# A change to a kernel

A Trainium2 kernel in raw Bass. Each change is traced through the code before it is run; then its result is given, and at the end why.

## The inputs

From the reference program:

~~~python
kernel_name = 'mk_rec_standalone_d1_rec_r8_160dc5'
~~~

The reference program's inputs, by name, type and shape:

~~~text
r_items: int32 [512, 50]
r_inputs: int32 [512, 50]
r_alias_inputs: int32 [512, 50]
L0_rec_item_features: float32 [12501, 128]
L0_rec_adj_row: int32 [150000]
L0_rec_adj_col: int32 [150000]
L0_rec_adj_val: float32 [150000]
L0_rec_emb: float32 [12501, 128]
L0_rec_w_1: float32 [256, 128]
L0_rec_w_2: float32 [128, 1]
L0_rec_glu1_w: float32 [128, 128]
L0_rec_glu1_b: float32 [128]
L0_rec_glu2_w: float32 [128, 128]
~~~

## The kernel

This version passes the check below. Parts that the changes do not touch are left out, as marked.

~~~python
from contextlib import ExitStack
import concourse.bass as bass
from concourse import mybir
ALU = mybir.AluOpType
ACT = mybir.ActivationFunctionType
AX_X = mybir.AxisListType.X
F32 = mybir.dt.float32
BF16 = mybir.dt.bfloat16
I32 = mybir.dt.int32
P = 128
W_K = 12.0
EPS = 1e-12
LAYERS = 2
def ge(eng, sem, value):
    if isinstance(value, int) and value <= 0:
        return
    eng.wait_ge(sem, value)
def recommender_program(nc, items, inputs, alias, features, adj_row, adj_col, adj_val, emb,
                        w_1, w_2, glu1_w, glu1_b, glu2_w, out):
    B, L = items.shape
    N, D = emb.shape
    E = adj_row.shape[0]
    BT = B // P
    BUCKET = 256
    NB = -(-N // BUCKET)
    ROWS = NB * BUCKET
    COLS = E // P
    TAIL = E - COLS * P
    C = 8
    SG = 8
    GR = -(-(COLS + 1) // (C * SG))
    R = 4
    NK = -(-(SG * C * P + NB * (R - 1)) // (R * P))
    LC = NK * R
    ECOLS = (GR * SG + 2) * C
    T = 24
    NT = -(-((E + GR * NB * (R - 1) + NB * (P - 1)) // P) // T) * T
    NST = NT // T
    Q = 4
    FAR = float(2 ** 20)
    SR, PR = 8, 4
    assert NST % 2 == 0 and SG % Q == 0 and D == P and 0 < TAIL < P and T % SR == 0 and SR % PR == 0
    LOOP = 2 * min(NST // 2 - 1, L // 2, NB // 2)
    LG = 4
    NG = -(-L // LG)
    PART = -(-NB // NG)
    NS = -(-N // 512)
    REM = N - (NS - 1) * 512
    TW = -(-NT // 3)
    with ExitStack() as ctx:
        def sb(name, shape, dt=F32):
            return ctx.enter_context(nc.sbuf_tensor(name, shape, dt))
        def sem(name):
            return ctx.enter_context(nc.semaphore(name))
        slots = nc.dram_tensor("sorted_edges", [NT * P // R, 2 * R], F32).ap()
        table1 = nc.dram_tensor("table1", [ROWS, D], F32).ap()
        combined = nc.dram_tensor("combined", [ROWS, D], F32).ap()
        acc = sb("acc", [P, ROWS])
# ... lines 59 to 61 left out
        def carve(base, words, dt=F32):
            v = base[:, at[0]:at[0] + words]
            at[0] += words
            return v if dt == F32 else v.bitcast(dt)
# ... lines 66 to 99 left out
        nh1 = carve(big, L * P)
        xT = carve(big, 2 * LG * P).rearrange("p (s n) -> p s n", s=2)
        ysum = carve(big, 2 * LG * P).rearrange("p (s n) -> p s n", s=2)
        nh2 = carve(big, 2 * LG * P).rearrange("p (s n) -> p s n", s=2)
        hsum = carve(big, 4 * D).rearrange("p (s d) -> p s d", s=4)
        hrow = carve(big, D)
        hsT = carve(big, P)
        bias2 = carve(big, P)
        beta = carve(big, L)
        sess = carve(big, 4 * D).rearrange("p (s d) -> p s d", s=4)
        selT = carve(big, P)
        junk = carve(big, D)
        rown = carve(big, 8)
        assert at[0] <= ROWS
        seq = ring[:, :].rearrange("p (h l d) -> p h l d", h=2, l=L)
        stage = sb("stage", [P, 4 * 512 * 2])
        ostage = stage[:, :].rearrange("p (s n) -> p s n", s=4)
        gnr = sb("gnr", [P, 2, 2, D])
        ident = sb("ident", [P, P])
# ... lines 119 to 127 left out
        sqj = sb("sqj", [P, 2, D])
        tot = sb("tot", [P, NB])
        ginv2 = sb("ginv2", [P, 2 * NB])
# ... lines 131 to 171 left out
        ssq = sb("ssq", [P, 2 * NB])
        ginv = sb("ginv", [P, 2 * NB])
        w1a = sb("w1a", [D, D])
        w1b = sb("w1b", [D, D])
# ... lines 176 to 178 left out
        g1T = sb("g1T", [D, D])
        g2T = sb("g2T", [D, D])
        b1c = sb("b1c", [D, 1])
# ... lines 182 to 184 left out
        bank = [ctx.enter_context(nc.psum_tensor(f"bank{i}", [P, 512], F32)) for i in range(8)]
        def octv(b):
            return bank[b][:, 0:NB * C].rearrange("p (b t) -> p b t", t=C)
# ... lines 188 to 194 left out
        s_v = sem("s_v")
# ... lines 196 to 239 left out
        s_ssq = sem("s_ssq")
# ... lines 241 to 246 left out
        s_nrm = sem("s_nrm")
        s_gi = sem("s_gi")
# ... lines 249 to 252 left out
        s_sq = s_g[0:2 * NG]
        s_x = sem("s_x")
        s_xc = sem("s_xc")
        s_hs = sem("s_hs")
        s_hT = sem("s_hT")
        s_z = sem("s_z")
        s_th = sem("s_th")
        s_hsc = sem("s_hsc")
        s_p2 = sem("s_p2")
        s_b2 = sem("s_b2")
        s_y = sem("s_y")
        s_ya = sem("s_ya")
        s_sg = sem("s_sg")
        s_bt = sem("s_bt")
        s_bm = sem("s_bm")
        s_ss = sem("s_ss")
        s_sn = sem("s_sn")
        s_sT = sem("s_sT")
        s_sTc = sem("s_sTc")
        s_sc = sem("s_sc")
        s_sca = sem("s_sca")
        s_scv = sem("s_scv")
        s_out = [sem(f"s_out{i}") for i in range(4)]
        block = ctx.enter_context(nc.Block())
        GRP = 7
# ... lines 278 to 285 left out
        def _(sp):
            sp.wait_ge(s_init, 3)
            for n, (dst, src) in enumerate(((e_row, adj_row), (e_col, adj_col), (e_val, adj_val))):
                sp.dma_start(dst[:, 0:COLS], src[0:COLS * P].rearrange("(p t) -> p t", t=COLS)).then_inc(s_edge, 16)
                sp.dma_start(dst[0:TAIL, COLS:COLS + 1],
                             src[COLS * P:E].rearrange("(p t) -> p t", t=1)).then_inc(s_edge, 16)
            sp.wait_ge(s_cst, 1)
            sp.dma_start(slots.rearrange("(p x) w -> p (x w)", p=P), acc[:, 0:NT * 2]).then_inc(s_zero, 16)
            sp.wait_ge(s_free, GR + 2)
            lines = slots.rearrange("(j x) w -> j (x w)", x=P // R)
            full = NT // P
            sp.dma_start(big[:, 0:full * 2 * P].rearrange("p (m w) -> p m w", m=full),
                         lines[0:full * P, :].rearrange("(m p) w -> p m w", p=P)).then_inc(s_meta, 16)
            sp.dma_start(big[0:NT - full * P, full * 2 * P:(full + 1) * 2 * P], lines[full * P:NT, :]
                         ).then_inc(s_meta, 16)
            for r in range(NB // GRP):
                sp.wait_ge(s_t1a, (GRP * (r + 1) + 1) // 2)
                sp.wait_ge(s_t1v, (GRP * (r + 1)) // 2)
                a, b = 2 * GRP * r, 2 * GRP * (r + 1)
                sp.dma_start(tab[0][:, a:b, :], big_rows[:, a:b, :]).then_inc(s_t1w, 16)
            sp.wait_ge(s_t1w, 16 * (NB // GRP))
            sp.dma_start(big_rows[:, 0:emb_full, :],
                         emb[0:emb_full * P, :].rearrange("(g p) d -> p g d", p=P)).then_inc(s_eld, 16)
            sp.wait_ge(s_fz, 1)
            sp.dma_start(big_rows[0:emb_rest, emb_full, :], emb[emb_full * P:N, :]).then_inc(s_eld, 16)
            sp.wait_ge(s_ec, NB)
            sp.dma_start(big_rows[0:emb_rest, emb_full, :], features[emb_full * P:N, :]).then_inc(s_fld, 16)
            sp.dma_start(big_rows[:, 0:emb_full, :],
                         features[0:emb_full * P, :].rearrange("(g p) d -> p g d", p=P)).then_inc(s_fld, 16)
            for r in range(NB // GRP):
                sp.wait_ge(s_cmb, GRP * (r + 1))
                a, b = 2 * GRP * r, 2 * GRP * (r + 1)
                sp.dma_start(tab[1][:, a:b, :], ring_rows[:, a:b, :]).then_inc(s_cw, 16)
            for bt in range(BT):
                for q in range(-(-NS // 2)):
                    m = (-(-NS // 2)) * bt + q
                    sp.wait_ge(s_sca, m + 1)
                    if 2 * q + 1 < NS:
                        sp.wait_ge(s_scv, (NS // 2) * bt + q + 1)
                    a, b = 1024 * q, min(1024 * q + 1024, N)
                    sp.dma_start(out[bt * P:(bt + 1) * P, a:b], ostage[:, m % 4, 0:b - a]).then_inc(s_out[m % 4], 16)
            total = (-(-NS // 2)) * BT
            for i in range(4):
                sp.wait_ge(s_out[i], 16 * ((total - i + 3) // 4))
# ... lines 330 to 357 left out
            def opened(n, waits):
                pool.wait_ge(s_gate, n + 1)
                for s, v in waits:
                    ge(pool, s, v)
                pool.tensor_tensor(gate[:, 0:1], gate[:, 1:2], gate[:, 1:2], ALU.add).then_inc(s_gate, 1)
# ... lines 363 to 373 left out
            def gather_step(layer, source, c, h):
                opened(GR + NST * layer + c, [(s_mr, NST * layer + c + 1)] +
                       ([(s_mm, NT * layer + T * (c - 1))] if not (isinstance(c, int) and c < 2) else []))
                for u in range(T):
                    s = h * T + u
                    pool.indirect_dma_start(msg[:, s, :], None, source,
                                            bass.IndirectOffsetOnAxis(cring[:, s:s + 1], 0)).then_inc(s_g[s], 16)
# ... lines 381 to 399 left out
        def _(act):
# ... lines 401 to 410 left out
            act.copy(g1T[:, :], bank[5][:, 0:D]).then_inc(s_wTc, 1)
            act.copy(g2T[:, :], bank[5][:, D:2 * D]).then_inc(s_wTc, 1)
            act.copy(eT[:, :], bank[5][:, 2 * D:2 * D + L]).then_inc(s_wTc, 1)
            act.wait_ge(s_pos, 1)
            act.copy(posb[:, :], bank[6][:, 0:L]).then_inc(s_posc, 1)
            def evacuate():
                act.copy(moved[:, :, :].rearrange("p c w -> p w c"),
                         bank[4][:, 0:2 * LC].rearrange("p (w c) -> p w c", w=2)).then_inc(s_gev, 1)
# ... lines 419 to 437 left out
            for m in range(-(-NT // P)):
                w = min(P, NT - P * m)
                act.wait_ge(s_mtr, m + 1)
                act.copy(m_val[:, m * P:m * P + w], bank[2 + m % 2][:, 0:w]).then_inc(s_mta, 1)
            for g in range(0, NB, 2):
                act.wait_ge(s_t1, g + 1)
                act.copy(big[:, 2 * D * g:2 * D * (g + 1)], bank[5][:, 0:2 * D]).then_inc(s_t1a, 1)
            act.wait_ge(s_eld, 32)
            def emb_rows(c, h):
                act.wait_ge(s_eT, c + 1)
                act.copy(idle[:, h:h + 1], ones[:, 0:1])
                act.copy(gnr[:, h, :, :], big_rows[:, bass.ds(2 * c, 2), :]).then_inc(s_ec, 1)
            with act.Fori(0, LOOP // 2) as i:
                for h in range(2):
# ... lines 452 to 454 left out
            for g in range(NB):
                act.wait_ge(s_t2, g + 1)
                act.copy(acc[:, 2 * D * g:2 * D * (g + 1)], bank[5 + g % 2][:, 0:2 * D]).then_inc(s_g2r, 1)
            act.wait_ge(s_g2r, NB)
            for g in range(NB):
                for q in range(2):
                    ge(act, s_ssq, 2 * g + q - 1)
                    act.activation(sqj[:, q, :], acc[:, (2 * g + q) * D:(2 * g + q + 1) * D], ACT.Square,
                                   scale=1.0 / (LAYERS + 1), accum_out=ssq[:, 2 * g + q:2 * g + q + 1]).then_inc(s_ssq, 1)
            act.wait_ge(s_ssq, 2 * NB)
            act.activation(ginv[:, :], ssq[:, :], ACT.Sqrt).then_inc(s_nrm, 1)
            def normalise(k):
                if k == 0:
                    act.wait_ge(s_gi, 3)
                for g in range(PART * k, min(NB, PART * (k + 1))):
                    ge(act, s_gnT, g - 1)
                    for q in range(2):
                        last = act.activation(gnr[:, g % 2, q, :], acc[:, (2 * g + q) * D:(2 * g + q + 1) * D], ACT.Copy,
                                              scale=ginv2[:, 2 * g + q:2 * g + q + 1])
                    last.then_inc(s_gn, 1)
            def tanh_step(bt, k):
                m, w = NG * bt + k, min(LG, L - LG * k)
                act.wait_ge(s_z, m + 1)
                ge(act, s_y, NG * (bt - 1) + k + 1)
                for j in range(w):
                    l = LG * k + j
                    last = act.activation(nh1[:, l * P:(l + 1) * P], bank[2 + m % 2][:, j * P:(j + 1) * P],
                                          ACT.Tanh, bias=posb[:, L - 1 - l:L - l])
                last.then_inc(s_th, 1)
            def read_in(bt, k):
                if bt == BT:
                    return
                m, w = NG * bt + k, min(LG, L - LG * k)
                if k < NG:
                    act.wait_ge(s_x, m + 1)
                    ge(act, s_z, m - 1)
                    act.copy(xT[:, m % 2, 0:w * P], bank[m % 2][:, 0:w * P]).then_inc(s_xc, 1)
                if k:
                    tanh_step(bt, k - 1)
            for k in range(NG + 1):
                read_in(0, k)
                normalise(k)
            for bt in range(BT):
                act.wait_ge(s_hT, bt + 1)
                act.copy(hsT[:, :], bank[4][:, P:2 * P]).then_inc(s_hsc, 1)
                for k in range(NG):
                    m, w = NG * bt + k, min(LG, L - LG * k)
                    act.wait_ge(s_ya, m + 1)
                    ge(act, s_bt, m - 1)
                    act.activation(nh2[:, m % 2, 0:w * P], ysum[:, m % 2, 0:w * P], ACT.Sigmoid).then_inc(s_sg, 1)
                    if k % 4 == 3:
                        read_in(bt + 1, k // 4)
                act.wait_ge(s_sn, 5 * bt + 1)
                act.activation(rown[:, 1:2], rown[:, 0:1], ACT.Sqrt).then_inc(s_sn, 1)
                for n in range(NS):
                    if n % 2:
                        if NG // 4 + n // 2 <= NG:
                            read_in(bt + 1, NG // 4 + n // 2)
                        continue
                    m = (-(-NS // 2)) * bt + n // 2
                    w = 512 if n < NS - 1 else REM
                    act.wait_ge(s_sc, NS * bt + n + 1)
                    ge(act, s_out[m % 4], 16 * (m // 4))
                    act.copy(ostage[:, m % 4, 0:w], bank[5][:, 0:w]).then_inc(s_sca, 1)
        @block.vector
        def _(dve):
# ... lines 521 to 528 left out
            def link(ins):
                chain[0] += 1
                ins.then_inc(s_v, 1)
                dve.wait_ge(s_v, chain[0])
            dve.wait_ge(s_edge, 96)
            dve.wait_ge(s_init, 5)
# ... lines 535 to 538 left out
            with dve.Fori(0, GR) as g:
# ... lines 540 to 544 left out
                dve.wait_ge(s_h, SG * (g + 1) + Q)
                dve.tensor_copy(gcnt[:, bass.ds(g, 1), :], bank[4][:, 0:NB].unsqueeze(1)).then_inc(s_red, 1)
            dve.wait_ge(s_red, GR + 1)
            link(dve.tensor_scalar(gpad_i[:, :, :], gcnt[:, :, :], float(R - 1), None, ALU.add))
# ... lines 549 to 585 left out
            def build(n, h):
                dve.tensor_tensor(oh[:, h, :, :], iota_bc[:, :, :],
                                  bkt[:, bass.ds(n * C, C)].unsqueeze(1).broadcast_to([P, NB, C]),
                                  ALU.is_equal).then_inc(s_oh, 1)
            def hot_columns(n, r):
                dve.wait_ge(s_val, C * n + 1)
                dve.tensor_tensor(hot_c[:, r, :, :], iota_c[:, :, :],
                                  place_c[:, r % 2, :].unsqueeze(1).broadcast_to([P, LC, C]), ALU.is_equal).then_inc(s_hc, 1)
            def hot_partitions(n, r, part):
                t = slice(part * C // 2, (part + 1) * C // 2)
                if part == 0:
                    dve.wait_ge(s_pm, n + 1)
                dve.tensor_tensor(at_p[:, r, t, :], iota_p[:, :].unsqueeze(1).broadcast_to([P, C // 2, P]),
                                  place_p[:, r % 2, t].unsqueeze(2).broadcast_to([P, C // 2, P]),
                                  ALU.is_equal).then_inc(s_hp, 1)
# ... lines 601 to 626 left out
            def targets(g, part):
                if part == 0:
                    dve.tensor_copy(dsnow[:, :], dscol[:, bass.ds(g, 1)])
                    dve.tensor_scalar(begun[0:NB + 1, :], block_at[0:NB + 1, :], lscol[:, bass.ds(g, 1)], None,
                                      ALU.is_ge).then_inc(s_bg, 1)
                else:
                    dve.wait_ge(s_dst, g + 1)
                    dve.wait_ge(s_free, g + 2)
                    dve.tensor_tensor(block_to[:, :], bank[7][:, 0:NK], block_id[:, :], ALU.add).then_inc(s_to, 1)
# ... lines 636 to 664 left out
            def fetch(c, h, layer):
                dve.tensor_copy(mlo[:, h * T:(h + 1) * T], m_lo[:, bass.ds(c * T, T)])
                dve.tensor_copy(mval[:, h * T:(h + 1) * T], m_val[:, bass.ds(c * T, T)])
                dve.tensor_copy(cring[:, h * T:(h + 1) * T], m_col[:, bass.ds(c * T, T)]).then_inc(s_mr, 1)
            def one_hot(u):
                dve.tensor_scalar(onehot[:, u % SR, :], iota_r[:, :], mlo[:, u:u + 1], mval[:, u:u + 1],
                                  ALU.is_equal, ALU.mult).then_inc(s_S, 1)
            def session_inputs():
                dve.wait_ge(s_sess, 48)
                dve.tensor_copy(al_f[:, :, :], al_i[:, :, :])
                link(dve.tensor_copy(it_f[:, :, :], it_i[:, :, :]))
                link(dve.tensor_scalar(it_n[:, :, :], it_f[:, :, :], 0.0, float(N), ALU.is_lt, ALU.mult))
                link(dve.tensor_tensor(it_f[:, :, :], it_f[:, :, :], it_n[:, :, :], ALU.add))
                link(dve.tensor_scalar(it_n[:, :, :], it_f[:, :, :], 0.0, float(N - 1), ALU.max, ALU.min))
                link(dve.tensor_scalar(mask[:, :, :], in_i[:, :, :], 0.0, None, ALU.not_equal))
                link(dve.tensor_reduce(mcnt[:, :], mask[:, :, :], AX_X, ALU.add))
                link(dve.reciprocal(mrec[:, :], mcnt[:, :]))
                for bt in range(BT):
                    link(dve.tensor_scalar(maskn[:, bt, :], mask[:, bt, :], mrec[:, bt:bt + 1], None, ALU.mult))
            def session_rows(l, v):
                dve.wait_ge(s_v, v + l)
                for bt in range(BT):
                    last = dve.scalar_tensor_tensor(junkl[:, bt, :], iota_l[:, :], al_f[:, bt, bass.ds(l, 1)],
                                                    it_n[:, bt, :], ALU.is_equal, ALU.mult,
                                                    accum_out=sidf[:, bass.ds(l, 1), bt])
                last.then_inc(s_v, 1)
            def add_embeddings(c, h):
                dve.wait_ge(s_eT, c + 3)
                dve.wait_ge(s_acc, NT + T * (c + 1) + 1)
                dve.tensor_tensor(acc[:, bass.ds(2 * D * c, 2 * D)], acc[:, bass.ds(2 * D * c, 2 * D)],
                                  bank[5 + h][:, 0:2 * D], ALU.add).then_inc(s_ea, 1)
            def round_step(layer, c, h, last=False):
                if not last:
                    fetch(c + 1, 1 - h, layer)
                for u in range(T):
                    j = NT * layer + T * c + u
                    dve.wait_ge(s_mm, j + 1)
                    if not last or u + SR < T:
                        if u + SR == T:
                            dve.wait_ge(s_mr, NST * layer + c + 2)
                        one_hot((h * T + u + SR) % (2 * T))
                    off = dve.value_load(tile_off[0:1, bass.ds(T * c + u, 1)], min_val=0, max_val=ROWS - BUCKET)
                    dve.wait_ge(s_acc, j + 1)
                    if layer and u == 0:
                        dve.wait_ge(s_ea, c + 2 if not isinstance(c, int) else min(c, NB) + 2)
                    dve.tensor_tensor(acc[:, bass.ds(off, BUCKET)], acc[:, bass.ds(off, BUCKET)],
                                      bank[u % PR][:, 0:BUCKET], ALU.add).then_inc(s_acc, 1)
                if layer == 0 and not (isinstance(c, int) and c >= L):
                    session_rows(c, v1)
# ... lines 714 to 717 left out
            for layer in range(LAYERS):
                if layer:
                    dve.wait_ge(s_mm, NT)
                fetch(0, 0, layer)
                dve.wait_ge(s_mr, NST * layer + 1)
                for u in range(SR):
                    one_hot(u)
# ... lines 725 to 734 left out
                if layer == 0:
                    chain[0] += L
                    dve.wait_ge(s_v, chain[0])
                    dve.tensor_copy(sidi[:, :, :], sidf[:, :, :]).then_inc(s_sid, 1)
                    for g in range(1, NB, 2):
# ... lines 740 to 743 left out
            dve.wait_ge(s_fld, 32)
            dve.wait_ge(s_mm, LAYERS * NT)
            for g in range(NB):
                cols = slice(2 * D * g, 2 * D * (g + 1))
                dve.wait_ge(s_g2r, g + 1)
                dve.scalar_tensor_tensor(ring[:, cols], acc[:, cols], 1.0 / (LAYERS + 1), big[:, cols],
                                         ALU.mult, ALU.add).then_inc(s_cmb, 1)
            dve.wait_ge(s_nrm, 1)
            dve.tensor_scalar(ginv[:, :], ginv[:, :], EPS, None, ALU.max).then_inc(s_gi, 1)
            dve.wait_ge(s_gi, 1)
            dve.reciprocal(ginv[:, :], ginv[:, :]).then_inc(s_gi, 1)
            dve.wait_ge(s_gi, 2)
            dve.tensor_scalar(ginv2[:, :], ginv[:, :], 1.0 / (LAYERS + 1), None, ALU.mult).then_inc(s_gi, 1)
            def operand(k):
                for g in range(PART * k, min(NB, PART * (k + 1))):
                    dve.wait_ge(s_gnT, g + 1)
                    dve.tensor_copy(acc[:, 2 * D * g:2 * D * (g + 1)], bank[5 + g % 2][:, 0:2 * D]).then_inc(s_gnc, 1)
            dve.wait_ge(s_cw, 16 * (NB // GRP))
            def read_in(bt, k):
                if bt == BT or k == NG:
                    return
                dve.wait_ge(s_sq[bt % 2 * NG + k], 16 * (NST + min(LG, L - LG * k) * (bt // 2 + 1)))
                dve.wait_ge(s_v, chain[0])
                for l in range(LG * k, min(L, LG * k + LG)):
                    if l >= 2:
                        dve.wait_ge(s_v, h_at[l - 2])
                        last = dve.scalar_tensor_tensor(hsum[:, l % 4, :], seq[:, bt % 2, l, :],
                                                        maskn[:, bt, l:l + 1], hsum[:, (l - 2) % 4, :],
                                                        ALU.mult, ALU.add)
                    else:
                        last = dve.tensor_scalar(hsum[:, l, :], seq[:, bt % 2, l, :], maskn[:, bt, l:l + 1],
                                                 None, ALU.mult)
                    last.then_inc(s_v, 1)
                    chain[0] += 1
                    h_at[l] = chain[0]
                if k == NG - 1:
                    dve.wait_ge(s_v, chain[0])
                    if bt:
                        dve.wait_ge(s_hT, bt)
                    dve.tensor_tensor(hrow[:, :], hsum[:, (L - 1) % 4, :], hsum[:, (L - 2) % 4, :],
                                      ALU.add).then_inc(s_hs, 1)
            def weigh(bt, k):
                m, w = NG * bt + k, min(LG, L - LG * k)
                dve.wait_ge(s_bt, m + 1)
                dve.tensor_tensor(beta[:, LG * k:LG * k + w], bank[(4, 7)[m % 2]][:, 0:w],
                                  mask[:, bt, LG * k:LG * k + w], ALU.mult).then_inc(s_bm, 1)
                dve.wait_ge(s_bm, m + 1)
                for l in range(LG * k, LG * k + w):
                    if l >= 2:
                        dve.wait_ge(s_v, e_at[l - 2])
                        last = dve.scalar_tensor_tensor(sess[:, l % 4, :], seq[:, bt % 2, l, :], beta[:, l:l + 1],
                                                        sess[:, (l - 2) % 4, :], ALU.mult, ALU.add)
                    else:
                        last = dve.tensor_scalar(sess[:, l, :], seq[:, bt % 2, l, :], beta[:, l:l + 1], None, ALU.mult)
                    last.then_inc(s_v, 1)
                    chain[0] += 1
                    e_at[l] = chain[0]
            h_at, e_at = {}, {}
            for k in range(NG):
                read_in(0, k)
                operand(k)
            for bt in range(BT):
                dve.wait_ge(s_p2, bt + 1)
                dve.tensor_scalar(bias2[:, :], bank[7][:, P:2 * P], b1c[:, 0:1], None, ALU.add).then_inc(s_b2, 1)
                dve.wait_ge(s_b2, bt + 1)
                for k in range(NG):
                    m, w = NG * bt + k, min(LG, L - LG * k)
                    dve.wait_ge(s_y, m + 1)
                    ge(dve, s_sg, m - 1)
                    dve.tensor_tensor(ysum[:, m % 2, 0:w * P].rearrange("p (l n) -> p l n", n=P),
                                      bank[5 + m % 2][:, 0:w * P].rearrange("p (l n) -> p l n", n=P),
                                      bias2[:, :].unsqueeze(1).broadcast_to([P, w, P]), ALU.add).then_inc(s_ya, 1)
                    if k:
                        weigh(bt, k - 1)
                    if k % 4 == 3:
                        read_in(bt + 1, k // 4)
                weigh(bt, NG - 1)
                dve.wait_ge(s_v, chain[0])
                dve.tensor_tensor(junk[:, :], sess[:, (L - 1) % 4, :], sess[:, (L - 2) % 4, :], ALU.add).then_inc(s_ss, 1)
                dve.wait_ge(s_ss, bt + 1)
                dve.tensor_tensor_reduce(sess[:, 0, :], junk[:, :], junk[:, :], 1.0, 0.0, ALU.mult, ALU.add,
                                         rown[:, 0:1]).then_inc(s_sn, 1)
                dve.wait_ge(s_sn, 5 * bt + 2)
                dve.tensor_scalar(rown[:, 2:3], rown[:, 1:2], EPS, None, ALU.max).then_inc(s_sn, 1)
                dve.wait_ge(s_sn, 5 * bt + 3)
                dve.reciprocal(rown[:, 3:4], rown[:, 2:3]).then_inc(s_sn, 1)
                dve.wait_ge(s_sn, 5 * bt + 4)
                dve.tensor_scalar(sess[:, 1, :], junk[:, :], rown[:, 3:4], W_K, ALU.mult, ALU.mult).then_inc(s_sn, 1)
                dve.wait_ge(s_sT, bt + 1)
                dve.tensor_copy(selT[:, :], bank[4][:, 2 * P:3 * P]).then_inc(s_sTc, 1)
                for n in range(1, NS, 2):
                    m = (-(-NS // 2)) * bt + n // 2
                    dve.wait_ge(s_sc, NS * bt + n + 1)
                    ge(dve, s_out[m % 4], 16 * (m // 4))
                    dve.tensor_copy(ostage[:, m % 4, 512:1024], bank[6][:, :]).then_inc(s_scv, 1)
                    if NG // 4 + n // 2 <= NG:
                        read_in(bt + 1, NG // 4 + n // 2)
        @block.tensor
        def _(pe):
            pe.wait_ge(s_wts, 112)
            pe.wait_ge(s_cst, 14)
            pe.transpose(bank[5][:, 0:D], g1[:, :], ident[:, :]).then_inc(s_wT, 1)
            pe.transpose(bank[5][:, D:2 * D], g2[:, :], ident[:, :]).then_inc(s_wT, 1)
            pe.transpose(bank[5][:, 2 * D:2 * D + L], erow[:, :], ident[0:L, 0:L]).then_inc(s_wT, 1)
            pe.wait_ge(s_wTc, 3)
            pe.matmul(bank[6][:, 0:L], w1a[:, :], eT[:, :], start=True, stop=True).then_inc(s_pos, 1)
            pe.wait_ge(s_posc, 1)
            pe.sem_inc(s_h, Q)
# ... lines 852 to 885 left out
            def permute(n, s):
                r = (s - 2) % Q
                for t in range(C):
                    if t % (C // 2) == 0:
                        pe.wait_ge(s_hp, 2 * n + t // (C // 2) + 1)
                    pe.wait_ge(s_val, C * (n + 2) + t + 2)
                    last = pe.matmul(bank[4][:, 0:2 * LC], at_p[:, r, t, :],
                                     at_c[:, r, t, :, :].rearrange("p w c -> p (w c)"),
                                     start=(s == 2 and t == 0), stop=(s == 1 and t == C - 1),
                                     skip_group_check=True)
                last.then_inc(s_pm, 1)
# ... lines 897 to 925 left out
            def transpose_embeddings(c, h):
                pe.wait_ge(s_ec, c + 1)
                pe.wait_ge(s_ea, c + 1)
                for q in range(2):
                    last = pe.transpose(bank[5 + h][:, q * D:(q + 1) * D], gnr[:, h, q, :], ident[:, :])
                last.then_inc(s_eT, 1)
            def products(layer, c, it, h):
                for u in range(T):
                    j = NT * layer + T * c + u
                    pe.wait_ge(s_g[h * T + u], 16 * ((NST // 2) * layer + it + 1))
                    pe.wait_ge(s_S, j + 1)
                    ge(pe, s_acc, j + 2 - PR)
                    pe.matmul(bank[u % PR][:, 0:BUCKET], msg[:, h * T + u, :], onehot[:, u % SR, :],
                              start=True, stop=True).then_inc(s_mm, 1)
            for layer in range(LAYERS):
                if layer == 1:
# ... lines 942 to 958 left out
                for g in range(NB):
# ... lines 960 to 966 left out
                    last.then_inc((s_t1, s_t2)[layer], 1)
            def operand(k):
                for g in range(PART * k, min(NB, PART * (k + 1))):
                    pe.wait_ge(s_gn, g + 1)
                    if g < 2:
                        pe.wait_ge(s_g2r, NB)
                    ge(pe, s_gnc, g - 1)
                    for q in range(2):
                        last = pe.transpose(bank[5 + g % 2][:, q * D:(q + 1) * D], gnr[:, g % 2, q, :], ident[:, :])
                    last.then_inc(s_gnT, 1)
            def first_product(bt, k):
                m, w = NG * bt + k, min(LG, L - LG * k)
                pe.wait_ge(s_xc, m + 1)
                ge(pe, s_th, m - 1)
                pe.matmul(bank[2 + m % 2][:, 0:w * P], w1b[:, :], xT[:, m % 2, 0:w * P],
                          start=True, stop=True).then_inc(s_z, 1)
            def read_in(bt, k):
                if bt == BT:
                    return
                m, w = NG * bt + k, min(LG, L - LG * k)
                if k < NG:
                    pe.wait_ge(s_sq[bt % 2 * NG + k], 16 * (NST + w * (bt // 2 + 1)))
                    ge(pe, s_xc, m - 1)
                    for j in range(w):
                        last = pe.transpose(bank[m % 2][:, j * P:(j + 1) * P], seq[:, bt % 2, LG * k + j, :],
                                            ident[:, :])
                    last.then_inc(s_x, 1)
                if k:
                    first_product(bt, k - 1)
            def read_out(bt, k):
                m, w = NG * bt + k, min(LG, L - LG * k)
                pe.wait_ge(s_sg, m + 1)
                ge(pe, s_bm, m - 1)
                for j in range(w):
                    last = pe.matmul(bank[(4, 7)[m % 2]][:, j:j + 1], nh2[:, m % 2, j * P:(j + 1) * P], w2c[:, :],
                                     start=True, stop=True)
                last.then_inc(s_bt, 1)
            for k in range(NG + 1):
                read_in(0, k)
                operand(k)
            for bt in range(BT):
                pe.wait_ge(s_hs, bt + 1)
                if bt:
                    pe.wait_ge(s_sTc, bt)
                pe.transpose(bank[4][:, P:2 * P], hrow[:, :], ident[:, :]).then_inc(s_hT, 1)
                pe.wait_ge(s_hsc, bt + 1)
                pe.matmul(bank[7][:, P:2 * P], g2T[:, :], hsT[:, :], start=True, stop=True).then_inc(s_p2, 1)
                for k in range(NG):
                    m, w = NG * bt + k, min(LG, L - LG * k)
                    pe.wait_ge(s_th, m + 1)
                    if k < 2:
                        pe.wait_ge(s_gnc, NB)
                        ge(pe, s_sca, (-(-NS // 2)) * bt)
                        ge(pe, s_scv, (NS // 2) * bt)
                    else:
                        pe.wait_ge(s_ya, m - 1)
                    pe.matmul(bank[5 + m % 2][:, 0:w * P], g1T[:, :], nh1[:, k * LG * P:(k * LG + w) * P],
                              start=True, stop=True).then_inc(s_y, 1)
                    if k:
                        if k == 1:
                            pe.wait_ge(s_b2, bt + 1)
                        read_out(bt, k - 1)
                    if k % 4 == 3:
                        read_in(bt + 1, k // 4)
                read_out(bt, NG - 1)
                pe.wait_ge(s_bm, NG * (bt + 1))
                pe.wait_ge(s_sn, 5 * (bt + 1))
                pe.transpose(bank[4][:, 2 * P:3 * P], sess[:, 1, :], ident[:, :]).then_inc(s_sT, 1)
                pe.wait_ge(s_sTc, bt + 1)
                for n in range(NS):
                    w = 512 if n < NS - 1 else REM
                    if n < 2:
                        pe.wait_ge(s_ya, NG * (bt + 1))
                    elif n % 2:
                        pe.wait_ge(s_scv, (NS // 2) * bt + n // 2)
                    else:
                        pe.wait_ge(s_sca, (-(-NS // 2)) * bt + n // 2)
                    pe.matmul(bank[5 + n % 2][:, 0:w], selT[:, :], acc[:, 512 * n:512 * n + w],
                              start=True, stop=True).then_inc(s_sc, 1)
                    if n % 2 and NG // 4 + n // 2 <= NG:
                        read_in(bt + 1, NG // 4 + n // 2)
_INS = ["r_items", "r_inputs", "r_alias_inputs", "L0_rec_item_features", "L0_rec_adj_row", "L0_rec_adj_col",
        "L0_rec_adj_val", "L0_rec_emb", "L0_rec_w_1", "L0_rec_w_2", "L0_rec_glu1_w", "L0_rec_glu1_b", "L0_rec_glu2_w"]
def kernel(**inputs):
    import numpy as _np
    import concourse.bacc as _bacc
    from concourse import mybir as _mybir
    from concourse.bass_utils import run_bass_kernel_spmd as _run
    nc = _bacc.Bacc("TRN2", target_bir_lowering=False, num_devices=1)
    arrays, args = {}, []
    for name in _INS:
        a = _np.ascontiguousarray(inputs[name])
        arrays[f"in_{name}"] = a
        args.append(nc.dram_tensor(f"in_{name}", a.shape, _mybir.dt.from_np(a.dtype), kind="ExternalInput").ap())
    shape = (inputs["r_items"].shape[0], inputs["L0_rec_emb"].shape[0])
    args.append(nc.dram_tensor("scores", shape, _mybir.dt.float32, kind="ExternalOutput").ap())
    recommender_program(nc, *args)
    r = _run(nc, [arrays], core_ids=[0])
    return r.results[0]["scores"]
~~~

## The check

Each version is built for the chip and then run in the instruction-level simulator with its race detector on. The run must end, and the outputs must be finite and agree with the reference within bounds. A version can fail by a data race, a semaphore race, a deadlock, NaN or inf, wrong values, a read of memory that it has not written, or a refusal by the build. The simulator fills memory that was never written with NaN and refuses most reads of bytes that still belong to an earlier tile.

## Change 1, to the kernel above

~~~diff
--- before.py
+++ after.py
@@ -46,6 +46,7 @@
     PART = -(-NB // NG)
     NS = -(-N // 512)
     REM = N - (NS - 1) * 512
+    assert PART * NG >= NB and 2 * NG >= NS
     TW = -(-NT // 3)
     with ExitStack() as ctx:
         def sb(name, shape, dt=F32):
@@ -456,13 +457,13 @@
                 act.wait_ge(s_t2, g + 1)
                 act.copy(acc[:, 2 * D * g:2 * D * (g + 1)], bank[5 + g % 2][:, 0:2 * D]).then_inc(s_g2r, 1)
             act.wait_ge(s_g2r, NB)
-            for g in range(NB):
-                for q in range(2):
-                    ge(act, s_ssq, 2 * g + q - 1)
-                    act.activation(sqj[:, q, :], acc[:, (2 * g + q) * D:(2 * g + q + 1) * D], ACT.Square,
-                                   scale=1.0 / (LAYERS + 1), accum_out=ssq[:, 2 * g + q:2 * g + q + 1]).then_inc(s_ssq, 1)
-            act.wait_ge(s_ssq, 2 * NB)
-            act.activation(ginv[:, :], ssq[:, :], ACT.Sqrt).then_inc(s_nrm, 1)
+            def squares(k):
+                for g in range(PART * k, min(NB, PART * (k + 1))):
+                    for q in range(2):
+                        ge(act, s_ssq, 2 * g + q - 1)
+                        act.activation(sqj[:, q, :], acc[:, (2 * g + q) * D:(2 * g + q + 1) * D], ACT.Square,
+                                       scale=1.0 / (LAYERS + 1), accum_out=ssq[:, 2 * g + q:2 * g + q + 1]
+                                       ).then_inc(s_ssq, 1)
             def normalise(k):
                 if k == 0:
                     act.wait_ge(s_gi, 3)
@@ -478,44 +479,44 @@
                 ge(act, s_y, NG * (bt - 1) + k + 1)
                 for j in range(w):
                     l = LG * k + j
-                    last = act.activation(nh1[:, l * P:(l + 1) * P], bank[2 + m % 2][:, j * P:(j + 1) * P],
+                    last = act.activation(nh1[:, l * P:(l + 1) * P], bank[1][:, j * P:(j + 1) * P],
                                           ACT.Tanh, bias=posb[:, L - 1 - l:L - l])
                 last.then_inc(s_th, 1)
             def read_in(bt, k):
-                if bt == BT:
+                if bt >= BT:
                     return
                 m, w = NG * bt + k, min(LG, L - LG * k)
                 if k < NG:
                     act.wait_ge(s_x, m + 1)
                     ge(act, s_z, m - 1)
-                    act.copy(xT[:, m % 2, 0:w * P], bank[m % 2][:, 0:w * P]).then_inc(s_xc, 1)
+                    act.copy(xT[:, m % 2, 0:w * P], bank[0][:, 0:w * P]).then_inc(s_xc, 1)
                 if k:
                     tanh_step(bt, k - 1)
             for k in range(NG + 1):
                 read_in(0, k)
-                normalise(k)
-            for bt in range(BT):
-                act.wait_ge(s_hT, bt + 1)
-                act.copy(hsT[:, :], bank[4][:, P:2 * P]).then_inc(s_hsc, 1)
+                squares(k)
+            act.wait_ge(s_ssq, 2 * NB)
+            act.activation(ginv[:, :], ssq[:, :], ACT.Sqrt).then_inc(s_nrm, 1)
+            for w in range(BT + 1):
                 for k in range(NG):
-                    m, w = NG * bt + k, min(LG, L - LG * k)
-                    act.wait_ge(s_ya, m + 1)
-                    ge(act, s_bt, m - 1)
-                    act.activation(nh2[:, m % 2, 0:w * P], ysum[:, m % 2, 0:w * P], ACT.Sigmoid).then_inc(s_sg, 1)
-                    if k % 4 == 3:
-                        read_in(bt + 1, k // 4)
-                act.wait_ge(s_sn, 5 * bt + 1)
-                act.activation(rown[:, 1:2], rown[:, 0:1], ACT.Sqrt).then_inc(s_sn, 1)
-                for n in range(NS):
-                    if n % 2:
-                        if NG // 4 + n // 2 <= NG:
-                            read_in(bt + 1, NG // 4 + n // 2)
-                        continue
-                    m = (-(-NS // 2)) * bt + n // 2
-                    w = 512 if n < NS - 1 else REM
-                    act.wait_ge(s_sc, NS * bt + n + 1)
-                    ge(act, s_out[m % 4], 16 * (m // 4))
-                    act.copy(ostage[:, m % 4, 0:w], bank[5][:, 0:w]).then_inc(s_sca, 1)
+                    if w < BT:
+                        m, n = NG * w + k, min(LG, L - LG * k) * P
+                        act.wait_ge(s_ya, m + 1)
+                        ge(act, s_bt, m - 1)
+                        act.activation(nh2[:, m % 2, 0:n], ysum[:, m % 2, 0:n], ACT.Sigmoid).then_inc(s_sg, 1)
+                    read_in(w + 1, k)
+                    if w == 0:
+                        normalise(k)
+                    elif 2 * k < NS:
+                        m = (-(-NS // 2)) * (w - 1) + k
+                        n = 512 if 2 * k < NS - 1 else REM
+                        act.wait_ge(s_sc, NS * (w - 1) + 2 * k + 1)
+                        ge(act, s_out[m % 4], 16 * (m // 4))
+                        act.copy(ostage[:, m % 4, 0:n], bank[5][:, 0:n]).then_inc(s_sca, 1)
+                read_in(w + 1, NG)
+                if w < BT:
+                    act.wait_ge(s_sn, 5 * w + 1)
+                    act.activation(rown[:, 1:2], rown[:, 0:1], ACT.Sqrt).then_inc(s_sn, 1)
         @block.vector
         def _(dve):
             dve.memset(e_row[:, COLS:ECOLS], -1).then_inc(s_init, 1)
@@ -748,19 +749,13 @@
                 dve.wait_ge(s_g2r, g + 1)
                 dve.scalar_tensor_tensor(ring[:, cols], acc[:, cols], 1.0 / (LAYERS + 1), big[:, cols],
                                          ALU.mult, ALU.add).then_inc(s_cmb, 1)
-            dve.wait_ge(s_nrm, 1)
-            dve.tensor_scalar(ginv[:, :], ginv[:, :], EPS, None, ALU.max).then_inc(s_gi, 1)
-            dve.wait_ge(s_gi, 1)
-            dve.reciprocal(ginv[:, :], ginv[:, :]).then_inc(s_gi, 1)
-            dve.wait_ge(s_gi, 2)
-            dve.tensor_scalar(ginv2[:, :], ginv[:, :], 1.0 / (LAYERS + 1), None, ALU.mult).then_inc(s_gi, 1)
             def operand(k):
                 for g in range(PART * k, min(NB, PART * (k + 1))):
                     dve.wait_ge(s_gnT, g + 1)
                     dve.tensor_copy(acc[:, 2 * D * g:2 * D * (g + 1)], bank[5 + g % 2][:, 0:2 * D]).then_inc(s_gnc, 1)
             dve.wait_ge(s_cw, 16 * (NB // GRP))
             def read_in(bt, k):
-                if bt == BT or k == NG:
+                if bt >= BT or k == NG:
                     return
                 dve.wait_ge(s_sq[bt % 2 * NG + k], 16 * (NST + min(LG, L - LG * k) * (bt // 2 + 1)))
                 dve.wait_ge(s_v, chain[0])
@@ -801,43 +796,53 @@
             h_at, e_at = {}, {}
             for k in range(NG):
                 read_in(0, k)
-                operand(k)
-            for bt in range(BT):
-                dve.wait_ge(s_p2, bt + 1)
-                dve.tensor_scalar(bias2[:, :], bank[7][:, P:2 * P], b1c[:, 0:1], None, ALU.add).then_inc(s_b2, 1)
-                dve.wait_ge(s_b2, bt + 1)
+            dve.wait_ge(s_nrm, 1)
+            dve.tensor_scalar(ginv[:, :], ginv[:, :], EPS, None, ALU.max).then_inc(s_gi, 1)
+            dve.wait_ge(s_gi, 1)
+            dve.reciprocal(ginv[:, :], ginv[:, :]).then_inc(s_gi, 1)
+            dve.wait_ge(s_gi, 2)
+            dve.tensor_scalar(ginv2[:, :], ginv[:, :], 1.0 / (LAYERS + 1), None, ALU.mult).then_inc(s_gi, 1)
+            for w in range(BT + 1):
+                if w < BT:
+                    dve.wait_ge(s_hT, w + 1)
+                    dve.tensor_copy(hsT[:, :], bank[4][:, P:2 * P]).then_inc(s_hsc, 1)
+                    dve.wait_ge(s_p2, w + 1)
+                    dve.tensor_scalar(bias2[:, :], bank[7][:, P:2 * P], b1c[:, 0:1], None, ALU.add).then_inc(s_b2, 1)
+                    dve.wait_ge(s_b2, w + 1)
                 for k in range(NG):
-                    m, w = NG * bt + k, min(LG, L - LG * k)
-                    dve.wait_ge(s_y, m + 1)
-                    ge(dve, s_sg, m - 1)
-                    dve.tensor_tensor(ysum[:, m % 2, 0:w * P].rearrange("p (l n) -> p l n", n=P),
-                                      bank[5 + m % 2][:, 0:w * P].rearrange("p (l n) -> p l n", n=P),
-                                      bias2[:, :].unsqueeze(1).broadcast_to([P, w, P]), ALU.add).then_inc(s_ya, 1)
-                    if k:
-                        weigh(bt, k - 1)
-                    if k % 4 == 3:
-                        read_in(bt + 1, k // 4)
-                weigh(bt, NG - 1)
-                dve.wait_ge(s_v, chain[0])
-                dve.tensor_tensor(junk[:, :], sess[:, (L - 1) % 4, :], sess[:, (L - 2) % 4, :], ALU.add).then_inc(s_ss, 1)
-                dve.wait_ge(s_ss, bt + 1)
-                dve.tensor_tensor_reduce(sess[:, 0, :], junk[:, :], junk[:, :], 1.0, 0.0, ALU.mult, ALU.add,
-                                         rown[:, 0:1]).then_inc(s_sn, 1)
-                dve.wait_ge(s_sn, 5 * bt + 2)
-                dve.tensor_scalar(rown[:, 2:3], rown[:, 1:2], EPS, None, ALU.max).then_inc(s_sn, 1)
-                dve.wait_ge(s_sn, 5 * bt + 3)
-                dve.reciprocal(rown[:, 3:4], rown[:, 2:3]).then_inc(s_sn, 1)
-                dve.wait_ge(s_sn, 5 * bt + 4)
-                dve.tensor_scalar(sess[:, 1, :], junk[:, :], rown[:, 3:4], W_K, ALU.mult, ALU.mult).then_inc(s_sn, 1)
-                dve.wait_ge(s_sT, bt + 1)
-                dve.tensor_copy(selT[:, :], bank[4][:, 2 * P:3 * P]).then_inc(s_sTc, 1)
-                for n in range(1, NS, 2):
-                    m = (-(-NS // 2)) * bt + n // 2
-                    dve.wait_ge(s_sc, NS * bt + n + 1)
-                    ge(dve, s_out[m % 4], 16 * (m // 4))
-                    dve.tensor_copy(ostage[:, m % 4, 512:1024], bank[6][:, :]).then_inc(s_scv, 1)
-                    if NG // 4 + n // 2 <= NG:
-                        read_in(bt + 1, NG // 4 + n // 2)
+                    if w < BT:
+                        m, n = NG * w + k, min(LG, L - LG * k)
+                        dve.wait_ge(s_y, m + 1)
+                        ge(dve, s_sg, m - 1)
+                        dve.tensor_tensor(ysum[:, m % 2, 0:n * P].rearrange("p (l n) -> p l n", n=P),
+                                          bank[2 + m % 2][:, 0:n * P].rearrange("p (l n) -> p l n", n=P),
+                                          bias2[:, :].unsqueeze(1).broadcast_to([P, n, P]), ALU.add).then_inc(s_ya, 1)
+                    if w and k == 0:
+                        dve.wait_ge(s_sT, w)
+                        dve.tensor_copy(selT[:, :], bank[4][:, 2 * P:3 * P]).then_inc(s_sTc, 1)
+                    if w < BT and k:
+                        weigh(w, k - 1)
+                    read_in(w + 1, k)
+                    if w == 0:
+                        operand(k)
+                    elif 2 * k + 1 < NS:
+                        m = (-(-NS // 2)) * (w - 1) + k
+                        dve.wait_ge(s_sc, NS * (w - 1) + 2 * k + 2)
+                        ge(dve, s_out[m % 4], 16 * (m // 4))
+                        dve.tensor_copy(ostage[:, m % 4, 512:1024], bank[6][:, :]).then_inc(s_scv, 1)
+                if w < BT:
+                    weigh(w, NG - 1)
+                    dve.wait_ge(s_v, chain[0])
+                    dve.tensor_tensor(junk[:, :], sess[:, (L - 1) % 4, :], sess[:, (L - 2) % 4, :], ALU.add).then_inc(s_ss, 1)
+                    dve.wait_ge(s_ss, w + 1)
+                    dve.tensor_tensor_reduce(sess[:, 0, :], junk[:, :], junk[:, :], 1.0, 0.0, ALU.mult, ALU.add,
+                                             rown[:, 0:1]).then_inc(s_sn, 1)
+                    dve.wait_ge(s_sn, 5 * w + 2)
+                    dve.tensor_scalar(rown[:, 2:3], rown[:, 1:2], EPS, None, ALU.max).then_inc(s_sn, 1)
+                    dve.wait_ge(s_sn, 5 * w + 3)
+                    dve.reciprocal(rown[:, 3:4], rown[:, 2:3]).then_inc(s_sn, 1)
+                    dve.wait_ge(s_sn, 5 * w + 4)
+                    dve.tensor_scalar(sess[:, 1, :], junk[:, :], rown[:, 3:4], W_K, ALU.mult, ALU.mult).then_inc(s_sn, 1)
         @block.tensor
         def _(pe):
             pe.wait_ge(s_wts, 112)
@@ -977,22 +982,17 @@
             def first_product(bt, k):
                 m, w = NG * bt + k, min(LG, L - LG * k)
                 pe.wait_ge(s_xc, m + 1)
-                ge(pe, s_th, m - 1)
-                pe.matmul(bank[2 + m % 2][:, 0:w * P], w1b[:, :], xT[:, m % 2, 0:w * P],
-                          start=True, stop=True).then_inc(s_z, 1)
-            def read_in(bt, k):
-                if bt == BT:
+                ge(pe, s_th, m)
+                pe.matmul(bank[1][:, 0:w * P], w1b[:, :], xT[:, m % 2, 0:w * P], start=True, stop=True).then_inc(s_z, 1)
+            def rows_in(bt, k):
+                if bt >= BT:
                     return
                 m, w = NG * bt + k, min(LG, L - LG * k)
-                if k < NG:
-                    pe.wait_ge(s_sq[bt % 2 * NG + k], 16 * (NST + w * (bt // 2 + 1)))
-                    ge(pe, s_xc, m - 1)
-                    for j in range(w):
-                        last = pe.transpose(bank[m % 2][:, j * P:(j + 1) * P], seq[:, bt % 2, LG * k + j, :],
-                                            ident[:, :])
-                    last.then_inc(s_x, 1)
-                if k:
-                    first_product(bt, k - 1)
+                pe.wait_ge(s_sq[bt % 2 * NG + k], 16 * (NST + w * (bt // 2 + 1)))
+                ge(pe, s_xc, m)
+                for j in range(w):
+                    last = pe.transpose(bank[0][:, j * P:(j + 1) * P], seq[:, bt % 2, LG * k + j, :], ident[:, :])
+                last.then_inc(s_x, 1)
             def read_out(bt, k):
                 m, w = NG * bt + k, min(LG, L - LG * k)
                 pe.wait_ge(s_sg, m + 1)
@@ -1001,50 +1001,55 @@
                     last = pe.matmul(bank[(4, 7)[m % 2]][:, j:j + 1], nh2[:, m % 2, j * P:(j + 1) * P], w2c[:, :],
                                      start=True, stop=True)
                 last.then_inc(s_bt, 1)
-            for k in range(NG + 1):
-                read_in(0, k)
-                operand(k)
-            for bt in range(BT):
-                pe.wait_ge(s_hs, bt + 1)
-                if bt:
-                    pe.wait_ge(s_sTc, bt)
-                pe.transpose(bank[4][:, P:2 * P], hrow[:, :], ident[:, :]).then_inc(s_hT, 1)
-                pe.wait_ge(s_hsc, bt + 1)
-                pe.matmul(bank[7][:, P:2 * P], g2T[:, :], hsT[:, :], start=True, stop=True).then_inc(s_p2, 1)
+            def scores(bt, n):
+                if bt < 0 or n >= NS:
+                    return
+                w = 512 if n < NS - 1 else REM
+                if n % 2:
+                    ge(pe, s_scv, (NS // 2) * bt + n // 2)
+                else:
+                    ge(pe, s_sca, (-(-NS // 2)) * bt + n // 2)
+                pe.matmul(bank[5 + n % 2][:, 0:w], selT[:, :], acc[:, 512 * n:512 * n + w],
+                          start=True, stop=True).then_inc(s_sc, 1)
+            for k in range(NG):
+                rows_in(0, k)
+                if k:
+                    first_product(0, k - 1)
+            first_product(0, NG - 1)
+            for w in range(BT + 1):
+                if w < BT:
+                    pe.wait_ge(s_hs, w + 1)
+                    ge(pe, s_bm, NG * w)
+                    pe.transpose(bank[4][:, P:2 * P], hrow[:, :], ident[:, :]).then_inc(s_hT, 1)
+                    pe.wait_ge(s_hsc, w + 1)
+                    pe.matmul(bank[7][:, P:2 * P], g2T[:, :], hsT[:, :], start=True, stop=True).then_inc(s_p2, 1)
                 for k in range(NG):
-                    m, w = NG * bt + k, min(LG, L - LG * k)
-                    pe.wait_ge(s_th, m + 1)
-                    if k < 2:
+                    if w < BT:
+                        m, n = NG * w + k, min(LG, L - LG * k) * P
+                        if k == 1:
+                            pe.wait_ge(s_b2, w + 1)
+                        if k:
+                            read_out(w, k - 1)
+                        pe.wait_ge(s_th, m + 1)
+                        ge(pe, s_ya, m - 1)
+                        pe.matmul(bank[2 + m % 2][:, 0:n], g1T[:, :], nh1[:, k * LG * P:k * LG * P + n],
+                                  start=True, stop=True).then_inc(s_y, 1)
+                    rows_in(w + 1, k)
+                    if w and k == 0:
+                        pe.wait_ge(s_sn, 5 * w)
+                        pe.transpose(bank[4][:, 2 * P:3 * P], sess[:, 1, :], ident[:, :]).then_inc(s_sT, 1)
+                        pe.wait_ge(s_sTc, w)
                         pe.wait_ge(s_gnc, NB)
-                        ge(pe, s_sca, (-(-NS // 2)) * bt)
-                        ge(pe, s_scv, (NS // 2) * bt)
-                    else:
-                        pe.wait_ge(s_ya, m - 1)
-                    pe.matmul(bank[5 + m % 2][:, 0:w * P], g1T[:, :], nh1[:, k * LG * P:(k * LG + w) * P],
-                              start=True, stop=True).then_inc(s_y, 1)
-                    if k:
-                        if k == 1:
-                            pe.wait_ge(s_b2, bt + 1)
-                        read_out(bt, k - 1)
-                    if k % 4 == 3:
-                        read_in(bt + 1, k // 4)
-                read_out(bt, NG - 1)
-                pe.wait_ge(s_bm, NG * (bt + 1))
-                pe.wait_ge(s_sn, 5 * (bt + 1))
-                pe.transpose(bank[4][:, 2 * P:3 * P], sess[:, 1, :], ident[:, :]).then_inc(s_sT, 1)
-                pe.wait_ge(s_sTc, bt + 1)
-                for n in range(NS):
-                    w = 512 if n < NS - 1 else REM
-                    if n < 2:
-                        pe.wait_ge(s_ya, NG * (bt + 1))
-                    elif n % 2:
-                        pe.wait_ge(s_scv, (NS // 2) * bt + n // 2)
-                    else:
-                        pe.wait_ge(s_sca, (-(-NS // 2)) * bt + n // 2)
-                    pe.matmul(bank[5 + n % 2][:, 0:w], selT[:, :], acc[:, 512 * n:512 * n + w],
-                              start=True, stop=True).then_inc(s_sc, 1)
-                    if n % 2 and NG // 4 + n // 2 <= NG:
-                        read_in(bt + 1, NG // 4 + n // 2)
+                    scores(w - 1, 2 * k)
+                    if k and w + 1 < BT:
+                        first_product(w + 1, k - 1)
+                    if w == 0:
+                        operand(k)
+                    scores(w - 1, 2 * k + 1)
+                if w + 1 < BT:
+                    first_product(w + 1, NG - 1)
+                if w < BT:
+                    read_out(w, NG - 1)
 _INS = ["r_items", "r_inputs", "r_alias_inputs", "L0_rec_item_features", "L0_rec_adj_row", "L0_rec_adj_col",
         "L0_rec_adj_val", "L0_rec_emb", "L0_rec_w_1", "L0_rec_w_2", "L0_rec_glu1_w", "L0_rec_glu1_b", "L0_rec_glu2_w"]
 def kernel(**inputs):
~~~

### Trace

1. Hunks in order.
 - Head: an assert on `PART * NG >= NB and 2 * NG >= NS`.
 - ACT: the squares loop becomes `squares(k)`, run after each `read_in(0, k)`. The `s_nrm` Sqrt follows. Tanh reads `bank[1]` and the xT copy reads `bank[0]`. The per-session loop becomes windows `w in range(BT + 1)` mixing sigmoid of w, read-in of w+1, `normalise` (w=0) and score copies of w-1.
 - DVE: the `s_gi` chain moves behind `read_in(0, *)`. The hsT copy moves here from ACT, ysum reads `bank[2 + m % 2]`, and selT and the odd score copies move to window w+1.
 - PE: `rows_in` on bank 0, `first_product` on bank 1, y on banks 2 and 3, `scores` on 5 and 6, with `operand` in window 0.

2. Sizes. `NG = ceil(L/4)`, `PART = ceil(NB/NG)`. `PART * NG >= NB` holds by the definition of a ceiling. `2 * NG >= NS` depends on L and N. `seq` splits `ring` into 2·L·D words, and the carve of `big` needs about 129·L + 4700 words, so L is near NB if `ring` has about ROWS columns. With L near NB, 2·NG is about NB/2 and NS = ceil(N/512) is about NB/2. For L=50, NB=49 as sample numbers: NG=13, NS=25, 26 >= 25, PART=4. The assert holds for these numbers, which are those of the printed input shapes. No buffer is added, so no space sum is needed.

3. Bank 0 is now single. PE `rows_in` does `ge(pe, s_xc, m)` before writing m, and ACT's copy m increments `s_xc`, so copies 0..m-1 are done. xT still has two slots: ACT waits `s_z >= m-1`, so product m-2 has read its slot. Trips: m=0 no wait; m=1 waits `s_xc` 1; m=NG waits NG.

4. Bank 1 is single. `first_product` m waits `s_xc >= m+1` and `s_th >= m`, so tanh m-1 has read the bank. Tanh waits `s_z >= m+1`. Could the round steps still be reading banks 0..3 by DVE? The rows come through `s_sq`, whose gathers read `combined`; its source `ring_rows` is written by DVE after its rounds, and SP's write waits `s_cmb`. The Pool lines that tie the gather to that write are left out and unchanged. DVE itself waits `s_cw`.

5. Banks 2 and 3. PE y waits `s_th >= m+1` and `s_ya >= m-1`, so ysum m-2 is done. ysum m waits `s_y >= m+1` and `s_sg >= m-1` for its slot. Sigmoid waits `s_ya >= m+1` and `s_bt >= m-1` for nh2. m is global, so an odd NG keeps parity across windows.

6. nh1 is one buffer over all sessions. Tanh (w+1, k-1) waits `s_y >= NG*w + k`, so y(w,k-1) has read the chunk. PE issues y(w,k-1) in trip k-1, before `first_product(w+1, k-1)` of trip k. This closes with no cycle.

7. Banks 4 and 7. Window start: `ge(pe, s_bm, NG * w)` means every weigh of earlier windows has read its columns. PE then writes hT, waits `s_hsc`, and writes p2 in bank 7; at k=1 it waits `s_b2` before `read_out(w,0)`. At k=0 no read_out is pending, so sT goes into bank 4, and `pe.wait_ge(s_sTc, w)` follows at once; the DVE read therefore never meets a PE write there. The Trainium skill's PSUM page makes simultaneous access to one bank and quadrant an error even at disjoint columns; the waits exclude that. `read_out` m waits `s_bm >= m-1`, two banks deep.

8. hsT, hrow, selT and sess. hsT is written by DVE, legal from PSUM into SBUF in fp32; its earlier reader is p2(w-1), which DVE waited for. hrow for w+1 is written after `s_hT >= w+1`. sess[:, 1] is read by the sT transpose, and DVE waits `s_sT` at k=0 before `weigh(w, 0)` at k=1 rewrites it. selT is rewritten after `s_sT >= w`, and that transpose follows all `scores(w-2, *)` in PE order; the TensorE page says matmuls complete in program order.

9. The `s_sn` count: reduce, ACT Sqrt, max, reciprocal, scale = 5 per session. ACT waits 5w+1, DVE 5w+2, +3, +4, PE in the next window 5w with w one larger. Same five increments.

10. Scores. PE calls n = 0..2NG-1 in order and returns at n >= NS. n=0 waits `s_sca` ceil·bt, n=1 `s_scv` floor·bt; n=4 waits two even copies of the session. For bt=0 the banks' earlier user is `operand`, and `pe.wait_ge(s_gnc, NB)` covers it and the bytes of acc. ACT's wait is `NS*(w-1) + 2k + 1`, DVE's +2. m is ceil(NS/2)·(w-1)+k on both, matching SP's `m`, and the slot waits `s_out[m % 4]` are kept.

11. Deadlock at a middle trip k of window w. PE: read_out(k-1) needs sigmoid k-1 from ACT trip k-1; y(k) needs tanh(w,k) from window w-1; rows_in needs copy k-1 from ACT trip k-1; score 2k needs ACT's copy of trip k-1; first_product(k-1) needs tanh(k-2) of ACT trip k-1; score 2k+1 needs DVE trip k-1. ACT trip k needs ysum k (after y), x k, z k-1 and score 2k, all of PE trip k. DVE trip k needs y k, then bt k-1, both given. No backward edge within a trip.

12. Edges. Window 0 start: DVE ends `read_in(0, *)` with `s_hs`, then waits `s_nrm`; ACT reaches it after tanh (0,NG-1), fed by `first_product(0, NG-1)`, which PE issues before waiting `s_hs`. Window 0 trip k: ACT `normalise(k)` feeds PE `operand(k)`, which feeds DVE; PE puts it after first_product(1,k-1), whose tanh precedes normalise(k-1). Window end: ACT `read_in(w+1, NG)` needs first_product(w+1,NG-1), before `read_out(w, NG-1)`. The last window, w=BT, only copies scores.

13. Does a gather for w+1 wait on something later than `rows_in(w+1, 0)`? Its half was last read by weigh(w-1), ended by `s_ss` in window w-1. If Pool instead waited `s_sT` of w-1, PE would block, since rows_in stands before that transpose. The Pool lines for sessions are left out; no printed line shows such a wait.

14. squares and acc. ACT reads acc after `s_g2r`. The overwriting `operand` copies need `s_gnT`, hence `s_gn`, hence `s_gi` 3, hence `s_nrm`, hence all squares. `squares(NG)` is empty. sqj is reused under `s_ssq >= 2g+q-1`.

15. DVE state between sessions. `read_in` opens with `s_v >= chain[0]`; weigh uses `e_at[l-2]` set in issue order on one engine. hsum's slots are free, because `s_hT` implies hrow was made. bias2 is rewritten after weigh(NG-1) waited `s_bt`, which depends on the last ysum. In the new loops `w` is not overwritten: they use `n` for widths, and the closures have their own `w`.

16. Every reuse inspected has a wait. The riskiest new access is bank 1 at one slot, closed by `ge(pe, s_th, m)`. What remains open is the unprinted Pool gate. The forecast is a pass.

Verdict before the run: it passes the check (chance of passing: 86 in 100).

### Result

The version passed the check.

## Why change 1 passed

A near version failed with a data race:

~~~text
PsumBankConflict: PSUM bank conflict (core 0): DVE READ(bank4) and the earlier PE WRITE(bank4) both use PSUM bank 4, partitions 0-31, and nothing orders them: the earlier instruction is PE instruction #8518 and engine DVE is only synchronized with PE instructions through #8517.
Prior Instruction I-15576 :  PE Matmult wait:S[s_hs]>=2 out=[dt.float32@bank4_set+128:[[512, 128], [1, 128]]] in=[dt.float32@ident_set:[[128, 128], [1, 128]], dt.float32@big_set+9984:[[12544, 128], [1, 128]]] start_tensor_calc=True stop_tensor_calc=True is_transpose=True tile_size=(128, 128) tile_position=(0, 0)  update:S[s_hT]++1
[cut]
~~~

From that version to this one:

~~~diff
--- before.py
+++ after.py
@@ -1020,4 +1020,5 @@
                 if w < BT:
                     pe.wait_ge(s_hs, w + 1)
+                    ge(pe, s_bm, NG * w)
                     pe.transpose(bank[4][:, P:2 * P], hrow[:, :], ident[:, :]).then_inc(s_hT, 1)
                     pe.wait_ge(s_hsc, w + 1)
@@ -1026,4 +1027,6 @@
                     if w < BT:
                         m, n = NG * w + k, min(LG, L - LG * k) * P
+                        if k == 1:
+                            pe.wait_ge(s_b2, w + 1)
                         if k:
                             read_out(w, k - 1)
~~~

The easiest place to break is bank 4 at a window boundary. PE writes `bank[4][:, P:2 * P]`, while DVE's last `weigh` may still be reading `read_out` columns in the same bank. The near version's message names a PE transpose waiting `S[s_hs]>=2`, so w = 1, against a DVE read of bank4.

The message's offset 9984 and partition step 12544 give NB = 49 and likely L = 50. Then NG = 13, and chunk m = 12 uses `bank[(4, 7)[m % 2]]`, which is bank 4. The DVE read fits `weigh(0, 12)`: DVE is synchronized through PE #8517, and the last matmul before that transpose in PE order belongs to `read_out(0, 12)`, on which this weigh waits.

`s_hs` cannot order it. DVE raises it in `read_in(w + 1, k)` at k = 12, and `weigh(w, NG - 1)` comes later in program order. `ge(pe, s_bm, NG * w)` asks for 13, which only that weigh completes.

The old kernel had `pe.wait_ge(s_bm, NG * (bt + 1))` and `s_sn` before the next window. The rule is on the PSUM page of the Trainium skill: two engines on one bank and quadrant collide even at disjoint columns. The message applies it.

The added `s_b2` wait orders nothing new in the printed code: `s_sg` already follows ysum, which follows `s_b2`. No run with either line alone is shown.

On a chip. No chip run of this version is shown, and a pass in the simulator leaves that open.

The trace in hindsight. The forecast was right. Step 7 decided it: it gave `ge(pe, s_bm, NG * w)` as the wait that frees bank 4, and the near run confirms it. Step 16 instead ranked bank 1 as riskiest.

Step 12 is false in "The last window, w=BT, only copies scores": PE also transposes sess and runs the score matmuls, and DVE also copies selT. Step 12 is also false in "whose tanh precedes normalise(k-1)": `tanh_step(1, k - 1)` runs in ACT's `read_in(1, k)`, after `normalise(k - 1)` and before `normalise(k)`. The tanh that precedes `normalise(k - 1)` is the one for k-2, which `first_product(1, k - 1)` waits for.

The pass agrees with Step 2's assert; the message's 9984 and 12544 agree with its sample L = 50 and NB = 49. It also shows the unprinted Pool gate caused no fault here. Steps 4 and 13 rested on those left-out lines.

To carry over. When work is moved across a window boundary, check that the semaphore guarding the first PSUM write is raised after the last read of that bank by the other engine, even when the columns differ.
